# A change to a kernel

A Trainium2 kernel in raw Bass. Each change is traced through the code before it is run; then its result is given, and at the end why.

## The inputs

From the reference program:

~~~python
kernel_name = 'mk_macaron_d1_jaxref_r8_d968ab'
_drawn_inputs = setup_inputs
def setup_inputs(seed: int=0):
    np.random.seed(seed)
    _w = jnp.asarray
    def _L0_attn_setup():
        import jax, jax.numpy as jnp
        import numpy as np
        D_MODEL = 128
        N_HEADS = 4
        N_KV_HEADS = 2
        HEAD_DIM = D_MODEL // N_HEADS
        N_REP = N_HEADS // N_KV_HEADS
        EPS_RMS = 1e-06
        EPS_NORM = 1e-12
        def _rmsnorm(x, w):
            var = jnp.mean(jnp.square(x), axis=-1, keepdims=True)
            return x * jax.lax.rsqrt(var + EPS_RMS) * w
        def _l2norm(x):
            n = jnp.sqrt(jnp.sum(jnp.square(x), axis=-1, keepdims=True))
            return x / jnp.maximum(n, EPS_NORM)
        key = jax.random.key(seed)
        ks = jax.random.split(key, 8)
        B, L = (2, 512)
        s = 0.02
        return {'x': jax.random.normal(ks[0], (B, L, D_MODEL), dtype=jnp.float32), 'norm_w': jnp.ones((D_MODEL,), dtype=jnp.float32), 'Wq': jax.random.normal(ks[1], (D_MODEL, N_HEADS * HEAD_DIM), dtype=jnp.float32) * s, 'Wk': jax.random.normal(ks[2], (D_MODEL, N_KV_HEADS * HEAD_DIM), dtype=jnp.float32) * s, 'Wv': jax.random.normal(ks[3], (D_MODEL, N_KV_HEADS * HEAD_DIM), dtype=jnp.float32) * s, 'Wo': jax.random.normal(ks[4], (N_HEADS * HEAD_DIM, D_MODEL), dtype=jnp.float32) * s, 'gate': jnp.asarray(0.1, dtype=jnp.float32), 'log_temperature': jnp.asarray(np.log(10.0), dtype=jnp.float32)}
    _L0_attn_in = _L0_attn_setup()
    def _L0_ffn_setup():
        import jax, jax.numpy as jnp
        import numpy as np
        DIM = 128
        HIDDEN = 384
        SCALE = 1.0 / 127.0
        def _dequant(w_int, dtype):
            return w_int.astype(dtype) * jnp.asarray(SCALE, dtype)
        key = jax.random.key(seed)
        k_x, k_g, k_u, k_d = jax.random.split(key, 4)
        x = jax.random.normal(k_x, (4, 256, DIM), dtype=jnp.float32)
        w_gate = jax.random.randint(k_g, (HIDDEN, DIM), -127, 128, dtype=jnp.int32)
        w_up = jax.random.randint(k_u, (HIDDEN, DIM), -127, 128, dtype=jnp.int32)
        w_down = jax.random.randint(k_d, (DIM, HIDDEN), -127, 128, dtype=jnp.int32)
        return {'x': x, 'w_gate': w_gate, 'w_up': w_up, 'w_down': w_down}
    _L0_ffn_in = _L0_ffn_setup()
    _d = {'L0_attn_x': _L0_attn_in['x'], 'L0_attn_norm_w': _L0_attn_in['norm_w'], 'L0_attn_Wq': _L0_attn_in['Wq'], 'L0_attn_Wk': _L0_attn_in['Wk'], 'L0_attn_Wv': _L0_attn_in['Wv'], 'L0_attn_Wo': _L0_attn_in['Wo'], 'L0_attn_gate': _L0_attn_in['gate'], 'L0_attn_log_temperature': _L0_attn_in['log_temperature'], 'L0_ffn_w_gate': _L0_ffn_in['w_gate'], 'L0_ffn_w_up': _L0_ffn_in['w_up'], 'L0_ffn_w_down': _L0_ffn_in['w_down']}
    _x0 = _d['L0_attn_x']
    _d['L0_attn_x'] = jax.random.normal(jax.random.fold_in(jax.random.key(seed), 1), (8, 1024, 128), dtype=_x0.dtype)
    del _x0
    return _d
def setup_inputs(seed=0):
    import zlib
    import numpy as np
    out = dict(_drawn_inputs(seed))
    spreads = {'L0_attn_norm_w': (1.0, 0.6)}
    factors = {'L0_attn_Wq': 64.0, 'L0_attn_Wk': 64.0, 'L0_attn_Wv': 64.0, 'L0_attn_Wo': 64.0}
    for name, (base, spread) in spreads.items():
        noise = np.random.default_rng([zlib.crc32(name.encode()), seed]).standard_normal(out[name].shape)
        drawn = base * np.exp(spread * noise) if base else spread * noise
        out[name] = jnp.asarray(drawn.astype(out[name].dtype))
    for name, factor in factors.items():
        out[name] = (out[name] * factor).astype(out[name].dtype)
    return out
~~~

## The kernel

This version passes the check below.

~~~python
import concourse.bass as bass
from concourse import mybir
from contextlib import ExitStack
dt = mybir.dt
ALU = mybir.AluOpType
ACT = mybir.ActivationFunctionType
AXX = mybir.AxisListType.X
def macaron_kernel(nc, x, norm_w, wq, wk, wv, wo, gate, log_temp, w_gate, w_up, w_down, out):
    f32, f16, bf16, i32 = dt.float32, dt.float16, dt.bfloat16, dt.int32
    P = 128
    B, L, D = x.shape
    HID = w_gate.shape[0]
    NJ = HID // P
    DQ, DK = wq.shape[1], wk.shape[1]
    HD = 32
    NH, NKV = DQ // HD, DK // HD
    NQK = NH + NKV
    TPC = 4
    CH = TPC * P
    NT = B * L // P
    NC = NT // TPC
    TPB = L // P
    QCS = L // CH
    LN_EPS, RMS_EPS, L2_MIN = 1e-5, 1e-6, 1e-12
    QSCALE = 64.0
    MASKED = -3e38
    xt = x.rearrange("b l d -> (b l) d").rearrange("(t p) d -> p t d", p=P)
    ot = out.rearrange("b l d -> (b l) d").rearrange("(t p) d -> p t d", p=P)
    ctx = ExitStack()
    with ctx:
        def sb(name, shape, d=f32):
            return ctx.enter_context(nc.sbuf_tensor(name, shape, d))
        def sem(name):
            return ctx.enter_context(nc.semaphore(name))
        X = sb("X", [P, NT, D])
        ident16 = sb("ident16", [P, P], f16)
        ident32 = sb("ident32", [P, P])
        causal = sb("causal", [P, P], bf16)
        ones32 = sb("ones32", [P, HD])
        eps_ln = sb("eps_ln", [P, TPC])
        eps_rms = sb("eps_rms", [P, TPC])
        one = sb("one", [P, TPC])
        nhalf = sb("nhalf", [P, TPC * NQK])
        w_int = sb("w_int", [P, 3 * NJ, P], i32)
        w_flt = sb("w_flt", [P, 3 * NJ, P])
        w_nat = sb("w_nat", [P, 2, 3 * NJ, P], f16)
        WT = sb("WT", [P, 2, 3 * NJ, P], f16)
        qkvo = sb("qkvo", [P, DQ + 2 * DK + D])
        QKVO = sb("QKVO", [P, 2, DQ + 2 * DK + D], f16)
        NQKV = DQ + 2 * DK
        normw = sb("normw", [P, 1])
        colmax = sb("colmax", [P, 4])
        m4 = sb("m4", [4, 4])
        pw = sb("pw", [P, 4])
        ipw = sb("ipw", [P, 4])
        lomax = sb("lomax", [P, 1])
        lo1 = sb("lo1", [1, 1])
        loflag = sb("loflag", [1, 1], i32)
        k_silu = sb("k_silu", [P, 1])
        k_isilu = sb("k_isilu", [P, 1])
        k_ffn = sb("k_ffn", [P, 1])
        k_lim = sb("k_lim", [P, 1])
        k_exp = sb("k_exp", [P, 1])
        k_wo = sb("k_wo", [P, 1])
        gate_t = sb("gate_t", [P, 1])
        lt_t = sb("lt_t", [P, 1])
        bns = sb("bns", [P, TPC, 6])
        MV = [sb(f"MV{i}", [P, TPC, 2]) for i in range(2)]
        RS = [sb(f"RS{i}", [P, TPC]) for i in range(2)]
        XN = [sb(f"XN{i}", [P, TPC, P]) for i in range(2)]
        XS = [sb(f"XS{i}", [P, 2, TPC, P], f16) for i in range(2)]
        XT = [sb(f"XT{i}", [P, 2, CH], f16) for i in range(2)]
        SG = [sb(f"SG{i}", [P, CH]) for i in range(NJ)]
        H = [sb(f"H{i}", [P, CH]) for i in range(NJ)]
        HH = [sb(f"HH{i}", [P, NJ, CH], f16) for i in range(2)]
        HL = [sb(f"HL{i}", [P, NJ, CH], f16) for i in range(2)]
        rv = [sb(f"rv{i}", [P, TPC]) for i in range(2)]
        RMS = [sb(f"RMS{i}", [P, TPC]) for i in range(2)]
        A1 = [sb(f"A1{i}", [P, TPC]) for i in range(2)]
        B1 = [sb(f"B1{i}", [P, TPC]) for i in range(2)]
        SQ = sb("SQ", [P, TPC, NQK * HD])
        SS = [sb(f"SS{i}", [P, TPC, NQK]) for i in range(2)]
        R = [sb(f"R{i}", [P, TPC, NQK]) for i in range(2)]
        QN = [sb(f"QN{i}", [P, TPC, NQK, HD]) for i in range(2)]
        ST = [sb(f"ST{i}", [P, TPC, NQK, 4, HD], f16) for i in range(2)]
        QT = [sb(f"QT{i}", [P, NH, L], f16) for i in range(2)]
        KT = [sb(f"KT{i}", [P, NKV, L], f16) for i in range(2)]
        V = [sb(f"V{i}", [P, TPB, NQKV]) for i in range(2)]
        PT = [sb(f"PT{i}", [P, NH, CH]) for i in range(2)]
        PVS = sb("PVS", [P, 2, CH])
        RD = sb("RD", [P, CH])
        bridge = sb("bridge", [P, 1])
        ON = sb("ON", [P, CH])
        OH = sb("OH", [P, CH], f16)
        OL = sb("OL", [P, CH], f16)
        bank = [ctx.enter_context(nc.psum_tensor(f"bank{i}", [P, 2, CH], f32)) for i in range(4)]
        GU = bank[0:NJ]
        XP = bank[3][:, 0, :].bitcast(f16).rearrange("p (s n) -> p s n", s=2)
        DN = bank[3][:, 1, :].rearrange("p (t d) -> p t d", t=TPC)
        SP_ = bank[0:2]
        PVD = bank[2][:, :, :]
        MB = [bank[3][:, i, :] for i in range(2)]
        s_xl = [sem(f"s_xl{i}") for i in range(2)]
        s_xin = [sem(f"s_xin{i}") for i in range(2)]
        (s_w, s_wo_in, s_one, s_wready, s_wprep, s_wt, s_wpe, s_kact, s_const) = [sem("s_" + n) for n in (
            "w", "wo_in", "one", "wready", "wprep", "wt", "wpe", "kact", "const")]
        (s_stat, s_rstd, s_xn, s_xh, s_xp, s_xt, s_gu, s_silu, s_h, s_hh, s_hl, s_dn,
         s_res, s_out) = [sem("s_" + n) for n in (
            "stat", "rstd", "xn", "xh", "xp", "xt", "gu", "silu", "h", "hh", "hl", "dn",
            "res", "out")]
        (a_stat, a_rstd, a_coef, a_xn, a_y, a_xh, a_xl, a_sq, a_ss, a_r, a_qn, a_hi, a_h2, a_lo, a_full,
         a_free, a_cp, a_s, a_exp, a_pv, a_pvc, a_rd, a_on, a_oh, a_ol) = [sem("a_" + n) for n in (
            "stat", "rstd", "coef", "xn", "y", "xh", "xl", "sq", "ss", "r", "qn", "hi", "h2", "lo",
            "full", "free", "cp", "s", "exp", "pv", "pvc", "rd", "on", "oh", "ol")]
        block = ctx.enter_context(nc.Block())
        def drive(eng, step, n, head, tail):
            for i in range(head):
                step(i, i)
            with eng.Fori(0, (n - head - tail) // 2) as it:
                for u in range(2):
                    step(head + u, it * 2 + (head + u))
            for i in range(n - tail, n):
                step(i, i)
        def tiles(c):
            return X[:, bass.ds(c * TPC, TPC), :] if not isinstance(c, int) else \
                X[:, c * TPC:(c + 1) * TPC, :]
        def tile(c, t):
            if isinstance(c, int):
                return X[:, c * TPC + t, :]
            return X[:, bass.ds(c * TPC + t, 1), :].rearrange("p t d -> p (t d)")
        def ffn_x_lo(e, k, c, ph):
            e.wait_ge(s_xh, c + NC * ph + 1)
            e.tensor_tensor(XS[k % 2][:, 1, :, :], XN[k % 2][:, :, :], XS[k % 2][:, 0, :, :],
                            ALU.subtract).then_inc(s_xl[k % 2], 2)
        def ffn_dve(e, ph):
            def stats(k, c):
                if ph == 0:
                    e.wait_ge(s_xin[k % 2], (c - k % 2) * 8 + 16)
                g = c + NC * ph
                if k >= 1 or ph:
                    e.wait_ge(s_stat, 2 * g)
                for t in range(TPC):
                    i = e.bn_stats(bns[:, t, :], tile(c, t))
                i.then_inc(s_stat, 1)
            def aggregate(k, c):
                for t in range(TPC):
                    i = e.bn_aggr(MV[k % 2][:, t, :], bns[:, t, :])
                i.then_inc(s_stat, 1)
            def normalise(k, c):
                g = c + NC * ph
                e.wait_ge(s_rstd, 2 * g + 2)
                if k >= 2 or ph:
                    e.wait_ge(s_xl[k % 2], g - k % 2)
                for t in range(TPC):
                    i = e.tensor_scalar(XN[k % 2][:, t, :], tile(c, t), MV[k % 2][:, t, 0:1],
                                        RS[k % 2][:, t:t + 1], ALU.subtract, ALU.mult)
                i.then_inc(s_xn, 1)
            def hidden(k, c, j):
                n = (c + NC * ph) * NJ + j
                e.wait_ge(s_silu, n + 1)
                if k >= 1 or ph:
                    e.wait_ge(s_hh, n - NJ + 1)
                    e.wait_ge(s_hl, n - NJ + 1)
                e.scalar_tensor_tensor(H[j][:, :], SG[j][:, :], k_isilu[:, 0:1], GU[j][:, 1, :],
                                       ALU.mult, ALU.mult).then_inc(s_h, 1)
            def residual(k, c):
                e.wait_ge(s_dn, c + NC * ph + 1)
                e.scalar_tensor_tensor(tiles(c), DN, k_ffn[:, 0:1], tiles(c),
                                       ALU.mult, ALU.add).then_inc(s_res, 1)
            def step(k, c):
                if k + 3 < NC:
                    e.wait_ge(s_stat, 2 * (c + 3 + NC * ph) + 1)
                if k + 2 < NC:
                    normalise(k + 2, c + 2)
                if k + 3 < NC:
                    aggregate(k + 3, c + 3)
                hidden(k, c, 0)
                hidden(k, c, 1)
                if k + 2 < NC and k % 2:
                    ffn_x_lo(e, k + 2, c + 2, ph)
                hidden(k, c, 2)
                if k + 4 < NC:
                    stats(k + 4, c + 4)
                if k >= 1:
                    residual(k - 1, c - 1)
            for c in range(4):
                stats(c, c)
                if c < 3:
                    e.wait_ge(s_stat, 2 * (c + NC * ph) + 1)
                    aggregate(c, c)
                if c < 2:
                    normalise(c, c)
                if c == 1:
                    ffn_x_lo(e, c, c, ph)
            drive(e, step, NC, 4, 4)
            residual(NC - 1, NC - 1)
        def ffn_pool(e, ph):
            def rstd(k, c):
                g = c + NC * ph
                e.wait_ge(s_stat, 2 * g + 2)
                if k >= 2 or ph:
                    e.wait_ge(s_xn, g - 1)
                e.tensor_tensor(RS[k % 2][:, :], MV[k % 2][:, :, 1], eps_ln[:, :], ALU.add)\
                    .then_inc(s_rstd, 1)
                e.wait_ge(s_rstd, 2 * g + 1)
                e.tensor_tensor(RS[k % 2][:, :], RS[k % 2][:, :], nhalf[:, 0:TPC], ALU.pow)\
                    .then_inc(s_rstd, 1)
            def h_lo(k, c, j):
                n = (c + NC * ph) * NJ + j
                e.wait_ge(s_hh, n + 1)
                e.tensor_tensor(HL[k % 2][:, j, :], H[j][:, :], HH[k % 2][:, j, :],
                                ALU.subtract).then_inc(s_hl, 1)
            def step(k, c):
                if k >= 1:
                    h_lo(k - 1, c - 1, 1)
                    h_lo(k - 1, c - 1, 2)
                if k + 2 < NC and not k % 2:
                    ffn_x_lo(e, k + 2, c + 2, ph)
                if k + 3 < NC:
                    rstd(k + 3, c + 3)
                h_lo(k, c, 0)
            for c in range(3):
                rstd(c, c)
                if c == 0:
                    ffn_x_lo(e, c, c, ph)
            drive(e, step, NC, 4, 4)
            h_lo(NC - 1, NC - 1, 1)
            h_lo(NC - 1, NC - 1, 2)
        def ffn_act(e, ph):
            def x_hi(k, c):
                g = c + NC * ph
                e.wait_ge(s_xn, g + 1)
                if k >= 2 or ph:
                    e.wait_ge(s_xp, g - 1)
                e.activation(XS[k % 2][:, 0, :, :], XN[k % 2][:, :, :], ACT.Copy).then_inc(s_xh, 1)
            def xt_out(k, c):
                e.wait_ge(s_xp, c + NC * ph + 1)
                e.activation(XT[k % 2][:, :, :], XP, ACT.Copy).then_inc(s_xt, 1)
            def silu(k, c, j):
                n = (c + NC * ph) * NJ + j
                e.wait_ge(s_gu, n + 1)
                if k >= 1 or ph:
                    e.wait_ge(s_h, n - NJ + 1)
                e.activation(SG[j][:, :], GU[j][:, 0, :], ACT.Silu, scale=k_silu[:, 0:1])\
                    .then_inc(s_silu, 1)
            def h_hi(k, c, j):
                n = (c + NC * ph) * NJ + j
                e.wait_ge(s_h, n + 1)
                if j == 0 and (k >= 2 or ph):
                    e.wait_ge(s_dn, c + NC * ph - 1)
                e.activation(HH[k % 2][:, j, :], H[j][:, :], ACT.Copy)\
                    .then_inc(s_hh, 1)
            def step(k, c):
                if k >= 1:
                    h_hi(k - 1, c - 1, 2)
                silu(k, c, 0)
                if k + 2 < NC:
                    x_hi(k + 2, c + 2)
                silu(k, c, 1)
                if k + 1 < NC:
                    xt_out(k + 1, c + 1)
                h_hi(k, c, 0)
                silu(k, c, 2)
                h_hi(k, c, 1)
            for c in range(2):
                x_hi(c, c)
            xt_out(0, 0)
            drive(e, step, NC, 4, 4)
            h_hi(NC - 1, NC - 1, 2)
        def ffn_pe(e, ph, low):
            def x_t(k, c):
                g = c + NC * ph
                e.wait_ge(s_xl[k % 2], g - k % 2 + 2)
                if k >= 1 or ph:
                    e.wait_ge(s_xt, g)
                for part in range(2):
                    for t in range(TPC):
                        i = e.transpose(XP[:, part, t * P:(t + 1) * P], XS[k % 2][:, part, t, :],
                                        ident16[:, :])
                i.then_inc(s_xp, 1)
            def gate_up(k, c, j):
                n = (c + NC * ph) * NJ + j
                if j == 0:
                    e.wait_ge(s_xt, c + NC * ph + 1)
                if k >= 1 or ph:
                    e.wait_ge(s_h, n - NJ + 1)
                for w in range(2):
                    passes = [(0, 0), (0, 1)] + [(1, 0)] * low
                    for a, (wp, xp) in enumerate(passes):
                        i = e.matmul(GU[j][:, w, :], WT[:, wp, w * NJ + j, :], XT[k % 2][:, xp, :],
                                     start=a == 0, stop=a == len(passes) - 1)
                i.then_inc(s_gu, 1)
            def down(k, c):
                g = c + NC * ph
                e.wait_ge(s_hl, (g + 1) * NJ)
                if k >= 1 or ph:
                    e.wait_ge(s_res, g)
                for t in range(TPC):
                    passes = [(hp, wp, j) for hp, wp in [(0, 0), (1, 0)] + [(0, 1)] * low
                              for j in range(NJ)]
                    for a, (hp, wp, j) in enumerate(passes):
                        i = e.matmul(DN[:, t, :],
                                     (HH, HL)[hp][k % 2][:, j, t * P:(t + 1) * P],
                                     WT[:, wp, 2 * NJ + j, :], start=a == 0,
                                     stop=a == len(passes) - 1)
                i.then_inc(s_dn, 1)
            def step(k, c):
                for j in range(NJ):
                    gate_up(k, c, j)
                    if j == 0 and k + 1 < NC:
                        x_t(k + 1, c + 1)
                if k >= 1:
                    down(k - 1, c - 1)
            x_t(0, 0)
            drive(e, step, NC, 4, 4)
            down(NC - 1, NC - 1)
        groups = [(qc, i) for qc in range(QCS) for i in range(TPC * (qc + 1))]
        NG = len(groups)
        G0 = TPC
        USES = {0: [("x", 0), ("x", 1)], 1: [("qkv", 0, 0), ("qkv", 0, 1)],
                2: [("qkv", 1, 0), ("qkv", 1, 1)], 3: [("wo", 1)],
                7: [("t", 0, 0), ("t", 0, 1)], 8: [("t", 0, 2), ("wo", 0)],
                10: [("t", 1, 0), ("t", 1, 1)], 11: [("t", 1, 2)]}
        FIRST = [("x", 0), ("x", 1)] + [("qkv", h, c) for h in range(2) for c in range(2)] + \
                [("t", h, j) for h in range(2) for j in range(3)]
        def uses_in(k, g):
            return [u for u in USES.get(g, [])
                    if not (u[0] != "wo" and k == B - 1) and not (u == ("wo", 1) and k == 0)]
        seq = [(None, u) for u in FIRST] + [(k, u) for k in range(B) for g in range(NG)
                                            for u in uses_in(k, g)] + [(B, ("wo", 1))]
        reads = {a_cp: 0, a_free: 0}
        USE = {}
        for n, (k, u) in enumerate(seq):
            s = a_cp if u[0] == "qkv" else a_free
            reads[s] += 1
            USE[k, u] = (n, s, reads[s])
        PER = {a_cp: 4, a_free: 10, a_full: 14}
        def at_batch(s, k, b, v):
            return v if k is None or isinstance(b, int) else v + (b - k) * PER[s]
        def await_full(e, k, b, u):
            n = USE[k, u][0]
            e.wait_ge(a_full, at_batch(a_full, k, b, n + 1))
            return MB[n % 2]
        def await_read(e, k, b, u):
            n, s, v = USE[k, u]
            e.wait_ge(s, at_batch(s, k, b, v))
        def width(g):
            qc, i = groups[g]
            return CH - max(0, i - TPC * qc) * P
        def att_pe(e):
            def scores(k, b, g, hp):
                qc, i = groups[g]
                n = width(g)
                q0 = (qc + 1) * CH - n
                G = b * NG + g
                if k * NG + g >= 1:
                    e.wait_ge(a_exp, 2 * G + hp - 1)
                if hp == 0 and i == 0:
                    u = ("t", qc, 2)
                    await_read(e, *((k - 1, b - 1) if k else (None, None)), u)
                diag = i >= TPC * qc
                for h in range(2):
                    o = SP_[hp][:, h, 0:n]
                    i_ = e.matmul(o, KT[k % 2][:, hp, i * P:(i + 1) * P],
                                  QT[k % 2][:, 2 * hp + h, q0:q0 + n], start=True, stop=True)
                if diag:
                    for h in range(2):
                        i_ = e.matmul(SP_[hp][:, h, 0:P], ident16[:, :], causal[:, :], start=False,
                                      stop=True, skip_group_check=True)
                i_.then_inc(a_s, 1)
            def weigh(k, b, g):
                qc, i = groups[g]
                n = width(g)
                G = b * NG + g
                e.wait_ge(a_exp, 2 * G + 2)
                if i == 0 and k * QCS + qc >= 1:
                    e.wait_ge(a_pvc, b * QCS + qc)
                done = i >= TPC * qc
                for h in range(NH):
                    v0 = DQ + DK + HD * (h // 2)
                    e.matmul(PVD[HD * h:HD * h + HD, 0, CH - n:CH], V[k % 2][:, i, v0:v0 + HD],
                             PT[g % 2][:, h, 0:n], start=i == 0, stop=done, skip_group_check=True)
                for h in range(NH):
                    i_ = e.matmul(PVD[HD * h:HD * h + HD, 1, CH - n:CH], ones32[:, :],
                                  PT[g % 2][:, h, 0:n], start=i == 0, stop=done,
                                  skip_group_check=True)
                i_.then_inc(a_pv, 1)
            def use(k, b, u):
                rb = 0 if k is None else b + 1 if u[0] != "wo" else b - u[1]
                n = USE[k, u][0]
                q = n % 2
                if n >= 2:
                    pk, pu = seq[n - 2]
                    if k is None or isinstance(b, int):
                        await_read(e, pk, pk, pu)
                    else:
                        await_read(e, pk, b + (pk - k), pu)
                m16 = MB[q].bitcast(f16)
                if u[0] == "x":
                    half = u[1]
                    e.wait_ge(a_xl, rb * 2 + half + 1)
                    for part in range(2):
                        for t in range(TPC):
                            i_ = e.transpose(m16[:, (part * TPC + t) * P:(part * TPC + t + 1) * P],
                                             XS[half][:, part, t, :], ident16[:, :])
                elif u[0] == "qkv":
                    half = u[1]
                    await_read(e, k, b, ("x", half))
                    for t in range(2):
                        tt = 2 * u[2] + t
                        for a, (xp, wp) in enumerate([(0, 0), (1, 0), (0, 1)]):
                            i_ = e.matmul(MB[q][:, t * NQKV:(t + 1) * NQKV],
                                          XT[half][:, xp, tt * P:(tt + 1) * P],
                                          QKVO[:, wp, 0:NQKV], start=a == 0, stop=a == 2)
                elif u[0] == "t":
                    e.wait_ge(a_lo, rb * 2 + u[1] + 1)
                    e.wait_ge(a_h2, rb * 2 + u[1] + 1)
                    for h in range(2):
                        for t in range(TPC):
                            i_ = e.transpose(
                                m16[:, (h * TPC + t) * P:(h * TPC + t + 1) * P],
                                ST[u[1]][:, t, 2 * u[2] + h, :, :].rearrange("p s d -> p (s d)"),
                                ident16[:, :])
                else:
                    e.wait_ge(a_ol, rb * 2 + u[1] + 1)
                    for t in range(TPC):
                        for a, (o_, wp) in enumerate([(OH, 0), (OL, 0), (OH, 1)]):
                            i_ = e.matmul(MB[q][:, t * P:(t + 1) * P], o_[:, t * P:(t + 1) * P],
                                          QKVO[:, wp, NQKV:], start=a == 0, stop=a == 2)
                i_.then_inc(a_full, 1)
            for u in FIRST:
                use(None, None, u)
            scores(0, 0, 0, 0)
            scores(0, 0, 0, 1)
            def step(k, b):
                for g in range(NG):
                    if g + 1 < NG:
                        scores(k, b, g + 1, 0)
                        scores(k, b, g + 1, 1)
                    elif k + 1 < B:
                        scores(k + 1, b + 1, 0, 0)
                        scores(k + 1, b + 1, 0, 1)
                    weigh(k, b, g)
                    for u in uses_in(k, g):
                        use(k, b, u)
            drive(e, step, B, 1, 3)
            use(B, B, ("wo", 1))
        def att_act(e):
            def exps(k, b, g):
                n = width(g)
                G = b * NG + g
                for hp in range(2):
                    e.wait_ge(a_s, 2 * G + hp + 1)
                    if hp == 0 and k * NG + g >= 2:
                        e.wait_ge(a_pv, G - 1)
                    e.activation(PT[g % 2][:, 2 * hp:2 * hp + 2, 0:n], SP_[hp][:, :, 0:n], ACT.Exp,
                                 scale=k_exp[:, 0:1]).then_inc(a_exp, 1)
            def x_hi(m, half, k, b):
                e.wait_ge(a_xn, m + 1)
                if m is not half:
                    await_full(e, k, b, ("x", half))
                e.activation(XS[half][:, 0, :, :], XN[half][:, :, :], ACT.Copy).then_inc(a_xh, 1)
            def qkv_out(kk, m, k, b, half):
                for c in range(2):
                    src = await_full(e, k, b, ("qkv", half, c))
                    t0 = half * TPC + 2 * c
                    e.activation(V[kk % 2][:, t0:t0 + 2, :], src.rearrange("p (t n) -> p t n", t=2),
                                 ACT.Copy).then_inc(a_cp, 1)
                await_read(e, k, b, ("qkv", half, 1))
                t0 = half * TPC
                if not (isinstance(m, int) and m < 1):
                    e.wait_ge(a_ss, 2 * m - 1)
                e.activation(SQ[:, :, :], V[kk % 2][:, t0:t0 + TPC, 0:DQ + DK], ACT.Square)\
                    .then_inc(a_sq, 1)
            def stack_hi(m, half):
                e.wait_ge(a_qn, m + 1)
                e.activation(ST[half][:, :, :, 0, :], QN[half][:, :, :, :], ACT.Copy).then_inc(a_hi, 1)
            def o_hi(m):
                e.wait_ge(a_on, m + 1)
                e.activation(OH[:, :], ON[:, :], ACT.Copy).then_inc(a_oh, 1)
            def pv_out(m, G, first=False):
                e.wait_ge(a_pv, G)
                if not first:
                    e.wait_ge(a_on, m)
                e.activation(PVS[:, :, :], PVD, ACT.Copy).then_inc(a_pvc, 1)
            for half in range(2):
                x_hi(half, half, None, None)
            for half in range(2):
                qkv_out(0, half, None, None, half)
            for half in range(2):
                stack_hi(half, half)
            for half in range(2):
                x_hi(2 + half, half, None, None)
            exps(0, 0, 0)
            def step(k, b):
                m0 = 2 * (b + 1)
                for g in range(NG):
                    if g == 0 and k >= 1:
                        pv_out(b * 2 - 1, b * NG)
                    if g == G0:
                        pv_out(b * 2, b * NG + G0, k == 0)
                    if g + 1 < NG:
                        exps(k, b, g + 1)
                    elif k + 1 < B:
                        exps(k + 1, b + 1, 0)
                    if g == 2 and k >= 1:
                        o_hi(b * 2 - 1)
                    if g == 6:
                        o_hi(b * 2)
                    if k + 1 < B:
                        if g in (1, 2):
                            qkv_out(k + 1, m0 + (g == 2), k, b, int(g == 2))
                        if g in (5, 7):
                            stack_hi(m0 + (g == 7), int(g == 7))
                    if k + 2 < B and g in (9, 10):
                        x_hi(m0 + 2 + (g == 10), int(g == 10), k, b)
            drive(e, step, B, 1, 3)
            pv_out(B * 2 - 1, B * NG)
            o_hi(B * 2 - 1)
        def att_pool(e):
            def rstds(m, half):
                e.wait_ge(a_stat, 2 * m + 2)
                if not (isinstance(m, int) and m < 2):
                    e.wait_ge(a_y, m - 1)
                e.tensor_tensor(rv[half][:, :], MV[half][:, :, 1], eps_ln[:, :], ALU.add).then_inc(a_coef, 1)
                e.wait_ge(a_coef, 5 * m + 1)
                e.tensor_tensor(RMS[half][:, :], rv[half][:, :], eps_rms[:, :], ALU.mult).then_inc(a_coef, 1)
                e.wait_ge(a_coef, 5 * m + 2)
                e.tensor_tensor(RMS[half][:, :], RMS[half][:, :], MV[half][:, :, 1], ALU.add)
                e.tensor_tensor(rv[half][:, :], rv[half][:, :], nhalf[:, 0:TPC], ALU.pow).then_inc(a_coef, 1)
                e.wait_ge(a_coef, 5 * m + 3)
                e.tensor_tensor(RMS[half][:, :], RMS[half][:, :], nhalf[:, 0:TPC], ALU.pow).then_inc(a_rstd, 1)
                e.tensor_tensor(A1[half][:, :], rv[half][:, :], one[:, :], ALU.add).then_inc(a_coef, 1)
                e.tensor_tensor(B1[half][:, :], rv[half][:, :], MV[half][:, :, 0], ALU.mult).then_inc(a_coef, 1)
            def x_lo(m, half):
                e.wait_ge(a_xh, m + 1)
                e.tensor_tensor(XS[half][:, 1, :, :], XN[half][:, :, :], XS[half][:, 0, :, :],
                                ALU.subtract).then_inc(a_xl, 1)
            def norms(m, half):
                e.wait_ge(a_ss, 2 * m + 2)
                if not (isinstance(m, int) and m < 2):
                    e.wait_ge(a_qn, m - 1)
                e.tensor_tensor(R[half][:, :, :], SS[half][:, :, :],
                                nhalf[:, :].rearrange("p (t h) -> p t h", t=TPC), ALU.pow)\
                    .then_inc(a_r, 1)
            def stack_lo(m, half):
                e.wait_ge(a_hi, m + 1)
                e.tensor_tensor(ST[half][:, :, 0:NH, 2, :], QN[half][:, :, 0:NH, :],
                                ST[half][:, :, 0:NH, 0, :], ALU.subtract)
                e.tensor_tensor(ST[half][:, :, NH:NQK, 1, :], QN[half][:, :, NH:NQK, :],
                                ST[half][:, :, NH:NQK, 0, :], ALU.subtract).then_inc(a_lo, 1)
            def o_lo(m):
                e.wait_ge(a_oh, m + 1)
                e.tensor_tensor(OL[:, :], ON[:, :], OH[:, :], ALU.subtract).then_inc(a_ol, 1)
            for half in range(2):
                rstds(half, half)
                x_lo(half, half)
            norms(0, 0)
            norms(1, 1)
            stack_lo(0, 0)
            stack_lo(1, 1)
            for half in range(2):
                rstds(2 + half, half)
                x_lo(2 + half, half)
            def step(k, b):
                m0 = 2 * (b + 1)
                nxt = k + 1 < B
                if k >= 1:
                    o_lo(b * 2 - 1)
                if nxt:
                    norms(m0, 0)
                    norms(m0 + 1, 1)
                    stack_lo(m0, 0)
                o_lo(b * 2)
                if k + 2 < B:
                    rstds(m0 + 2, 0)
                if nxt:
                    stack_lo(m0 + 1, 1)
                if k + 2 < B:
                    rstds(m0 + 3, 1)
                    x_lo(m0 + 2, 0)
                    x_lo(m0 + 3, 1)
            drive(e, step, B, 1, 3)
            o_lo(B * 2 - 1)
        def att_dve(e):
            def stats(m, c, half):
                if not (isinstance(m, int) and m < 2):
                    e.wait_ge(a_coef, 5 * m - 5)
                if not (isinstance(m, int) and m < 1):
                    e.wait_ge(a_stat, 2 * m)
                for t in range(TPC):
                    i = e.bn_stats(bns[:, t, :], tile(c, t))
                i.then_inc(a_stat, 1)
                e.wait_ge(a_stat, 2 * m + 1)
                e.memset(bridge[:, :], 0.0)
                for t in range(TPC):
                    i = e.bn_aggr(MV[half][:, t, :], bns[:, t, :])
                i.then_inc(a_stat, 1)
            def normalise(m, c, half):
                e.wait_ge(a_rstd, m + 1)
                if not (isinstance(m, int) and m < 2):
                    e.wait_ge(a_xl, m - 1)
                for t in range(TPC):
                    i = e.tensor_scalar(XN[half][:, t, :], tile(c, t), MV[half][:, t, 0:1],
                                        RMS[half][:, t:t + 1], ALU.subtract, ALU.mult)
                i.then_inc(a_xn, 1)
            def add_norm(m, c, half):
                e.wait_ge(a_coef, 5 * m + 5)
                e.wait_ge(a_xn, m + 1)
                for t in range(TPC):
                    i = e.tensor_scalar(tile(c, t), tile(c, t), A1[half][:, t:t + 1], B1[half][:, t:t + 1],
                                        ALU.mult, ALU.subtract)
                i.then_inc(a_y, 1)
            def xt_out(k, b, half):
                src = await_full(e, k, b, ("x", half))
                e.tensor_copy(XT[half][:, :, :], src.bitcast(f16).rearrange("p (s n) -> p s n", s=2))\
                    .then_inc(a_free, 1)
            def sums(m, half):
                e.wait_ge(a_sq, m + 1)
                if not (isinstance(m, int) and m < 2):
                    e.wait_ge(a_r, m - 1)
                e.tensor_reduce(SS[half][:, :, :], SQ[:, :, :].rearrange("p t (h d) -> p t h d", d=HD),
                                AXX, ALU.add).then_inc(a_ss, 1)
                e.wait_ge(a_ss, 2 * m + 1)
                e.tensor_scalar(SS[half][:, :, :], SS[half][:, :, :], 1.0 / (QSCALE * QSCALE), k_lim[:, 0:1],
                                ALU.mult, ALU.max).then_inc(a_ss, 1)
            def unit(kk, m, half):
                e.wait_ge(a_r, m + 1)
                if not (isinstance(m, int) and m < 2):
                    e.wait_ge(a_lo, m - 1)
                t0 = half * TPC
                e.tensor_tensor(
                    QN[half][:, :, :, :],
                    V[kk % 2][:, t0:t0 + TPC, 0:DQ + DK].rearrange("p t (h d) -> p t h d", d=HD),
                    R[half][:, :, :].unsqueeze(3).to_broadcast([P, TPC, NQK, HD]), ALU.mult)\
                    .then_inc(a_qn, 1)
            def stack_hi2(m, half):
                e.wait_ge(a_hi, m + 1)
                e.tensor_copy(ST[half][:, :, 0:NH, 1, :], ST[half][:, :, 0:NH, 0, :])
                e.tensor_copy(ST[half][:, :, NH:NQK, 2, :], ST[half][:, :, NH:NQK, 0, :]).then_inc(a_h2, 1)
            def t_out(kk, k, b, half, j):
                src = await_full(e, k, b, ("t", half, j)).bitcast(f16)
                src = src.rearrange("p (h n) -> p h n", h=2)
                cols = slice(half * CH, half * CH + CH)
                dst = QT[kk % 2][:, 2 * j:2 * j + 2, cols] if j < 2 else KT[kk % 2][:, :, cols]
                e.tensor_copy(dst, src).then_inc(a_free, 1)
            def o_norm(m, first=False):
                e.wait_ge(a_pvc, m + 1)
                if not first:
                    e.wait_ge(a_ol, m)
                e.reciprocal(RD[:, :], PVS[:, 1, :]).then_inc(a_rd, 1)
                e.wait_ge(a_rd, m + 1)
                e.tensor_tensor(ON[:, :], PVS[:, 0, :], RD[:, :], ALU.mult).then_inc(a_on, 1)
            def wo_out(k, b, u, c):
                src = await_full(e, k, b, u).rearrange("p (t d) -> p t d", t=TPC)
                e.scalar_tensor_tensor(tiles(c), src, k_wo[:, 0:1], tiles(c), ALU.mult, ALU.add)\
                    .then_inc(a_free, 1)
            for half in range(2):
                stats(half, half, half)
                normalise(half, half, half)
                add_norm(half, half, half)
            for half in range(2):
                xt_out(None, None, half)
            sums(0, 0)
            sums(1, 1)
            for half in range(2):
                unit(0, half, half)
                stack_hi2(half, half)
                for j in range(3):
                    t_out(0, None, None, half, j)
            for half in range(2):
                stats(2 + half, 2 + half, half)
                normalise(2 + half, 2 + half, half)
                add_norm(2 + half, 2 + half, half)
            def step(k, b):
                m0 = (b + 1) * 2
                nxt = k + 1 < B
                if nxt:
                    xt_out(k, b, 0)
                    xt_out(k, b, 1)
                if k >= 1:
                    o_norm(b * 2 - 1)
                if nxt:
                    sums(m0, 0)
                    sums(m0 + 1, 1)
                if k >= 1:
                    wo_out(k, b, ("wo", 1), b * 2 - 1)
                if nxt:
                    unit(k + 1, m0, 0)
                o_norm(b * 2, k == 0)
                if nxt:
                    stack_hi2(m0, 0)
                    if k + 2 < B:
                        stats(m0 + 2, m0 + 2, 0)
                    unit(k + 1, m0 + 1, 1)
                    if k + 2 < B:
                        stats(m0 + 3, m0 + 3, 1)
                    stack_hi2(m0 + 1, 1)
                    for j in range(3):
                        t_out(k + 1, k, b, 0, j)
                    if k + 2 < B:
                        normalise(m0 + 2, m0 + 2, 0)
                wo_out(k, b, ("wo", 0), b * 2)
                if k + 2 < B:
                    normalise(m0 + 3, m0 + 3, 1)
                if nxt:
                    for j in range(3):
                        t_out(k + 1, k, b, 1, j)
                if k + 2 < B:
                    add_norm(m0 + 2, m0 + 2, 0)
                    add_norm(m0 + 3, m0 + 3, 1)
            drive(e, step, B, 1, 3)
            o_norm(B * 2 - 1)
            wo_out(B, B, ("wo", 1), B * 2 - 1)
        def at(v):
            return [[0, P], [1, 1]]
        @block.sync
        def _(e):
            e.dma_start(X[:, 0:TPC, :], xt[:, 0:TPC, :]).then_inc(s_xin[0], 16)
            e.dma_start(w_int[:, 0:NJ, :], w_gate.rearrange("(j p) d -> p j d", p=P)).then_inc(s_w, 16)
            e.dma_start(w_int[:, NJ:2 * NJ, :], w_up.rearrange("(j p) d -> p j d", p=P))\
                .then_inc(s_w, 16)
            e.dma_start(w_int[:, 2 * NJ:3 * NJ, :], w_down.rearrange("d (j p) -> d j p", p=P))\
                .then_inc(s_w, 16)
            e.dma_start(X[:, TPC:2 * TPC, :], xt[:, TPC:2 * TPC, :]).then_inc(s_xin[1], 16)
            for c in range(2, NC):
                e.wait_ge(s_xin[c % 2], (c // 2) * 16)
                e.dma_start(X[:, c * TPC:(c + 1) * TPC, :], xt[:, c * TPC:(c + 1) * TPC, :])\
                    .then_inc(s_xin[c % 2], 16)
            for c in range(NC):
                e.wait_ge(s_res, NC + c + 1)
                e.dma_start(ot[:, c * TPC:(c + 1) * TPC, :], X[:, c * TPC:(c + 1) * TPC, :])\
                    .then_inc(s_out, 16)
            e.wait_ge(s_out, NC * 16)
        @block.gpsimd
        def _(e):
            e.memset(ident16[:, :], 0.0)
            e.memset(ident32[:, :], 0.0)
            e.memset(causal[:, :], 0.0)
            e.memset(ones32[:, :], 1.0)
            e.memset(nhalf[:, :], -0.5)
            e.memset(eps_ln[:, :], LN_EPS)
            e.memset(eps_rms[:, :], RMS_EPS)
            e.memset(one[:, :], 1.0)
            e.memset(ST[0][:, :, :, 3, :], 0.0)
            e.memset(ST[1][:, :, :, 3, :], 0.0).then_inc(s_const, 1)
            e.wait_ge(s_const, 1)
            e.memset(ST[0][:, :, NH:NQK, 3, 0:1], 1.0)
            e.memset(ST[1][:, :, NH:NQK, 3, 0:1], 1.0)
            for m in (ident16, ident32):
                e.affine_select(out=m[:, :], in_=m[:, :], compare_op=ALU.not_equal, fill=1.0, base=0,
                                pattern=[[-1, P]], channel_multiplier=1)
            e.affine_select(out=causal[:, :], in_=causal[:, :], compare_op=ALU.is_ge, fill=MASKED,
                            base=0, pattern=[[1, P]], channel_multiplier=-1).then_inc(s_const, 1)
            ffn_pool(e, 0)
            att_pool(e)
            ffn_pool(e, 1)
        @block.scalar
        def _(e):
            e.dma_start(qkvo[:, 0:DQ], wq).then_inc(s_wo_in, 16)
            e.dma_start(qkvo[:, DQ:DQ + DK], wk).then_inc(s_wo_in, 16)
            e.dma_start(qkvo[:, DQ + DK:NQKV], wv).then_inc(s_wo_in, 16)
            e.dma_start(qkvo[:, NQKV:], wo).then_inc(s_wo_in, 16)
            e.dma_start(normw[:, :], norm_w.rearrange("(p a) -> p a", a=1)).then_inc(s_wo_in, 16)
            e.dma_start(gate_t[:, :], bass.AP(gate.tensor, 0, at(0))).then_inc(s_wo_in, 16)
            e.dma_start(lt_t[:, :], bass.AP(log_temp.tensor, 0, at(0))).then_inc(s_wo_in, 16)
            e.wait_ge(s_wo_in, 7 * 16)
            e.activation(k_exp[:, :], lt_t[:, :], ACT.Exp).then_inc(s_kact, 1)
            e.wait_ge(s_wready, 1)
            ffn_act(e, 0)
            att_act(e)
            ffn_act(e, 1)
        @block.vector
        def _(e):
            n = [0]
            def link(i):
                n[0] += 1
                i.then_inc(s_one, 1)
                e.wait_ge(s_one, n[0])
            e.wait_ge(s_w, 3 * 16)
            link(e.tensor_copy(w_flt[:, :, :], w_int[:, :, :]))
            e.tensor_reduce(colmax[:, 0:1], w_flt[:, 0:2 * NJ, :].rearrange("p a b -> p (a b)"), AXX,
                            ALU.max, apply_absolute_value=True)
            e.tensor_reduce(colmax[:, 1:2], w_flt[:, 2 * NJ:, :].rearrange("p a b -> p (a b)"), AXX,
                            ALU.max, apply_absolute_value=True)
            e.wait_ge(s_wo_in, 7 * 16)
            link(e.tensor_scalar(qkvo[:, 0:NQKV], qkvo[:, 0:NQKV], normw[:, 0:1], None, ALU.mult))
            e.tensor_reduce(colmax[:, 2:3], qkvo[:, 0:NQKV], AXX, ALU.max, apply_absolute_value=True)
            e.tensor_reduce(colmax[:, 3:4], qkvo[:, NQKV:], AXX, ALU.max, apply_absolute_value=True)\
                .then_inc(s_wprep, 1)
            e.wait_ge(s_wpe, 1)
            link(e.tensor_reduce(m4[:, 0:1], bank[0][0:4, 0, 0:P], AXX, ALU.max))
            link(e.tensor_scalar(m4[:, 1:2], m4[:, 0:1], 1e-30, None, ALU.max))
            link(e.tensor_scalar(m4[:, 2:3].bitcast(i32), m4[:, 1:2].bitcast(i32), 0x7f800000, None,
                                 ALU.bitwise_and))
            e.tensor_scalar(m4[:, 3:4], m4[:, 2:3], 2.0, None, ALU.mult).then_inc(s_wprep, 1)
            e.wait_ge(s_wpe, 2)
            link(e.tensor_copy(pw[:, :], bank[1][:, 0, 0:4]))
            link(e.tensor_scalar(ipw[:, :].bitcast(i32), pw[:, :].bitcast(i32), -1.0,
                                 float(0x7f000000), ALU.mult, ALU.add))
            link(e.tensor_scalar(w_flt[:, 0:2 * NJ, :], w_flt[:, 0:2 * NJ, :], ipw[:, 0:1], None,
                                 ALU.mult))
            link(e.tensor_scalar(w_flt[:, 2 * NJ:, :], w_flt[:, 2 * NJ:, :], ipw[:, 1:2], None,
                                 ALU.mult))
            link(e.tensor_copy(w_nat[:, 0, :, :], w_flt[:, :, :]))
            link(e.tensor_tensor(w_nat[:, 1, :, :], w_flt[:, :, :], w_nat[:, 0, :, :], ALU.subtract))
            e.tensor_reduce(lomax[:, :], w_nat[:, 1, :, :].rearrange("p a b -> p (a b)"), AXX,
                            ALU.max, apply_absolute_value=True).then_inc(s_wprep, 1)
            e.wait_ge(s_wpe, 3)
            link(e.tensor_reduce(lo1[:, :], bank[1][0:1, 1, 0:P], AXX, ALU.max))
            e.tensor_scalar(loflag[:, :], lo1[:, :], 0.0, None, ALU.is_gt).then_inc(s_wprep, 1)
            w16 = WT[:, :, :, :].rearrange("p s j n -> p (s j) n")
            for r in range(3):
                e.wait_ge(s_wpe, 4 + r)
                lo, hi = 8 * r, min(8 * r + 8, 6 * NJ)
                src = bank[2 + r // 2][:, r % 2, :].bitcast(f16).rearrange("p (j n) -> p j n", n=P)
                e.tensor_copy(w16[:, lo:hi, :], src[:, 0:hi - lo, :])
            link(e.tensor_scalar(qkvo[:, 0:NQKV], qkvo[:, 0:NQKV], ipw[:, 2:3], None, ALU.mult))
            link(e.tensor_scalar(qkvo[:, NQKV:], qkvo[:, NQKV:], ipw[:, 3:4], None, ALU.mult))
            link(e.tensor_copy(QKVO[:, 0, :], qkvo[:, :]))
            link(e.tensor_tensor(QKVO[:, 1, :], qkvo[:, :], QKVO[:, 0, :], ALU.subtract))
            link(e.tensor_scalar(k_silu[:, :], pw[:, 0:1], 1.0 / 127.0, None, ALU.mult))
            link(e.reciprocal(k_isilu[:, :], k_silu[:, :]))
            link(e.tensor_scalar(k_ffn[:, :], k_silu[:, :], k_silu[:, 0:1], 0.5 / 127.0, ALU.mult,
                                 ALU.mult))
            link(e.tensor_scalar(k_ffn[:, :], k_ffn[:, :], pw[:, 1:2], None, ALU.mult))
            link(e.tensor_scalar(k_lim[:, :], ipw[:, 2:3], ipw[:, 2:3], None, ALU.mult))
            link(e.tensor_scalar(k_lim[:, :], k_lim[:, :], (L2_MIN / QSCALE) ** 2, 1e-37, ALU.mult,
                                 ALU.max))
            link(e.tensor_scalar(k_wo[:, :], gate_t[:, :], pw[:, 2:3], pw[:, 3:4], ALU.mult, ALU.mult))
            e.wait_ge(s_kact, 1)
            e.tensor_scalar(k_exp[:, :], k_exp[:, :], 1.0 / (QSCALE * QSCALE), None, ALU.mult)\
                .then_inc(s_wready, 1)
            e.wait_ge(s_const, 2)
            ffn_dve(e, 0)
            att_dve(e)
            ffn_dve(e, 1)
        @block.tensor
        def _(e):
            e.wait_ge(s_const, 2)
            e.wait_ge(s_wprep, 1)
            e.matmul(bank[0][0:4, 0, 0:P], colmax[:, :], ident32[:, :], is_transpose=True,
                     start=True, stop=True).then_inc(s_wpe, 1)
            e.wait_ge(s_wprep, 2)
            e.matmul(bank[1][:, 0, 0:4], m4[:, 3:4].to_broadcast([4, P]), ident32[0:4, 0:4],
                     start=True, stop=True).then_inc(s_wpe, 1)
            e.wait_ge(s_wprep, 3)
            e.matmul(bank[1][0:1, 1, 0:P], lomax[:, :], ident32[:, :], is_transpose=True,
                     start=True, stop=True).then_inc(s_wpe, 1)
            blocks = [(s, j) for s in range(2) for j in range(3 * NJ)]
            for r in range(3):
                dst = bank[2 + r // 2][:, r % 2, :].bitcast(f16)
                for a, (s, j) in enumerate(blocks[8 * r:8 * r + 8]):
                    i = e.transpose(dst[:, a * P:(a + 1) * P], w_nat[:, s, j, :], ident16[:, :])
                i.then_inc(s_wpe, 1)
            e.wait_ge(s_wready, 1)
            low = e.value_load(loflag[0:1, 0:1], min_val=0, max_val=1)
            def ffn(ph):
                with e.If(low > 0):
                    ffn_pe(e, ph, 1)
                with e.Else():
                    ffn_pe(e, ph, 0)
            ffn(0)
            e.wait_ge(s_res, NC)
            att_pe(e)
            await_read(e, B, B, ("wo", 1))
            ffn(1)
_INS = ["L0_attn_x", "L0_attn_norm_w", "L0_attn_Wq", "L0_attn_Wk", "L0_attn_Wv", "L0_attn_Wo",
        "L0_attn_gate", "L0_attn_log_temperature", "L0_ffn_w_gate", "L0_ffn_w_up", "L0_ffn_w_down"]
def kernel(**inputs):
    import numpy as _np
    import concourse.bacc as _bacc
    from concourse.bass_utils import run_bass_kernel_spmd as _run
    nc = _bacc.Bacc("TRN2", target_bir_lowering=False, num_devices=1)
    arrays, args = {}, []
    for name in _INS:
        a = _np.ascontiguousarray(inputs[name])
        if a.ndim == 0:
            a = a.reshape(1)
        arrays[f"in_{name}"] = a
        args.append(nc.dram_tensor(f"in_{name}", a.shape, mybir.dt.from_np(a.dtype),
                                   kind="ExternalInput").ap())
    shape = arrays["in_L0_attn_x"].shape
    args.append(nc.dram_tensor("result", shape, mybir.dt.float32, kind="ExternalOutput").ap())
    macaron_kernel(nc, *args)
    r = _run(nc, [arrays], core_ids=[0])
    return r.results[0]["result"]
~~~

## The check

Each version is built for the chip and then run in the instruction-level simulator with its race detector on. The run must end, and the outputs must be finite and agree with the reference within bounds. A version can fail by a data race, a semaphore race, a deadlock, NaN or inf, wrong values, a read of memory that it has not written, or a refusal by the build. The simulator fills memory that was never written with NaN and refuses most reads of bytes that still belong to an earlier tile.

## Change 1, to the kernel above

~~~diff
--- before.py
+++ after.py
@@ -168,21 +168,21 @@
                 e.scalar_tensor_tensor(tiles(c), DN, k_ffn[:, 0:1], tiles(c),
                                        ALU.mult, ALU.add).then_inc(s_res, 1)
             def step(k, c):
+                hidden(k, c, 0)
+                if k >= 2:
+                    residual(k - 2, c - 2)
                 if k + 3 < NC:
                     e.wait_ge(s_stat, 2 * (c + 3 + NC * ph) + 1)
                 if k + 2 < NC:
                     normalise(k + 2, c + 2)
                 if k + 3 < NC:
                     aggregate(k + 3, c + 3)
-                hidden(k, c, 0)
                 hidden(k, c, 1)
-                if k + 2 < NC and k % 2:
-                    ffn_x_lo(e, k + 2, c + 2, ph)
+                if k + 1 < NC and not k % 2:
+                    ffn_x_lo(e, k + 1, c + 1, ph)
                 hidden(k, c, 2)
                 if k + 4 < NC:
                     stats(k + 4, c + 4)
-                if k >= 1:
-                    residual(k - 1, c - 1)
             for c in range(4):
                 stats(c, c)
                 if c < 3:
@@ -190,9 +190,8 @@
                     aggregate(c, c)
                 if c < 2:
                     normalise(c, c)
-                if c == 1:
-                    ffn_x_lo(e, c, c, ph)
             drive(e, step, NC, 4, 4)
+            residual(NC - 2, NC - 2)
             residual(NC - 1, NC - 1)
         def ffn_pool(e, ph):
             def rstd(k, c):
@@ -214,8 +213,8 @@
                 if k >= 1:
                     h_lo(k - 1, c - 1, 1)
                     h_lo(k - 1, c - 1, 2)
-                if k + 2 < NC and not k % 2:
-                    ffn_x_lo(e, k + 2, c + 2, ph)
+                if k + 1 < NC and k % 2:
+                    ffn_x_lo(e, k + 1, c + 1, ph)
                 if k + 3 < NC:
                     rstd(k + 3, c + 3)
                 h_lo(k, c, 0)
@@ -254,14 +253,14 @@
                 if k >= 1:
                     h_hi(k - 1, c - 1, 2)
                 silu(k, c, 0)
+                silu(k, c, 1)
+                h_hi(k, c, 0)
+                if k + 1 < NC:
+                    xt_out(k + 1, c + 1)
+                silu(k, c, 2)
+                h_hi(k, c, 1)
                 if k + 2 < NC:
                     x_hi(k + 2, c + 2)
-                silu(k, c, 1)
-                if k + 1 < NC:
-                    xt_out(k + 1, c + 1)
-                h_hi(k, c, 0)
-                silu(k, c, 2)
-                h_hi(k, c, 1)
             for c in range(2):
                 x_hi(c, c)
             xt_out(0, 0)
~~~

### Trace

1. Diff hunks in order.
 - `ffn_dve` `step`: `hidden(k, c, 0)` moves first. `residual` becomes `residual(k - 2, c - 2)` under `k >= 2`, right after it (DN, X, `s_dn`, `s_res`). `ffn_x_lo` becomes chunk k+1 under `not k % 2`, still after `hidden(k, c, 1)` (XN, XS, `s_xh`, `s_xl`).
 - `ffn_dve` prologue: the `c == 1` call of `ffn_x_lo` goes. The tail gains `residual(NC - 2, NC - 2)`.
 - `ffn_pool` `step`: `ffn_x_lo` becomes chunk k+1 under `k % 2`.
 - `ffn_act` `step`: new order silu 0, silu 1, h_hi 0, xt_out(k+1), silu 2, h_hi 1, x_hi(k+2).
 - `ffn_pe` is untouched.

2. Sizes: B=8, L=1024, so NT = 64, NC = 16, NJ = 3. `drive(e, step, NC, 4, 4)` runs k = 0..3 straight, four loop trips of two steps with k = 4, 5, then k = 12..15.

3. Does every chunk still receive its low part exactly once? DVE at k = 0, 2, ..., 14 makes chunks 1, 3, ..., 15. Pool makes chunk 0 in its prologue and, at k = 1, 3, ..., 13, chunks 2, 4, ..., 14. The last pool candidate, k = 15, fails `k + 1 < NC`. Each of `s_xl[0]` and `s_xl[1]` keeps one incrementing engine, by 2 each time. Coverage and counts close.

4. Residual coverage: steps k = 2..15 make residuals 0..13, and the tail makes 14 and 15. Each waits `s_dn >= c + NC*ph + 1` with its own shifted c, and `s_res` still counts 16 per phase. PE `down(k-1)` waits `s_res >= k-1`, that is, residuals 0..k-2. Residual k-2 is issued on DVE in step k after `hidden(k, c, 0)`, which needs only gate_up(k, 0), and PE issues that before down(k-1). Residual k-2 itself needs down(k-2), issued at the end of PE step k-1. No cycle arises from this move alone.

5. Does `hidden(k, c, 0)` in first place hold anything up? At k=0 it waits `s_silu >= 1`. ACT issues silu(0,0) after x_hi(0), x_hi(1) and xt_out(0). x_hi(1) needs normalise(1), which is in the DVE prologue. xt_out(0) needs x_t(0), which needs `s_xl[0] >= 2` from the pool prologue call for chunk 0. gate_up(0,0) needs `s_xt >= 1`. All of these are available, so hidden(0,0) is released. Then normalise(2) waits `s_rstd >= 6` and `s_xl[0] >= 2`; pool `rstd(2)` waits `s_stat >= 6` and `s_xn >= 1`, both met by the prologue. `aggregate(3)` needs `s_stat >= 7`, met by `stats(3)`.

6. Who now supplies chunk 1's low part before PE needs it? PE `step(0, 0)` runs gate_up(0,0), then, because of `if j == 0 and k + 1 < NC: x_t(k + 1, c + 1)`, x_t(1), and only then gate_up(0,1). x_t(1) opens with `e.wait_ge(s_xl[k % 2], g - k % 2 + 2)`; with k = g = 1 that is `s_xl[1] >= 2`. In phase 0 `s_xl[1]` starts at 0.

7. The only increment of `s_xl[1]` to 2 comes from `ffn_x_lo` with k = 1. The prologue call that made it is deleted. The pool calls touch only chunk 0 and even chunks, so they raise only `s_xl[0]`. The remaining call is in DVE step 0: `if k + 1 < NC and not k % 2: ffn_x_lo(e, k + 1, c + 1, ph)`, placed after `hidden(k, c, 1)`.

8. Can hidden(0,1) pass before x_t(1)? It waits `s_silu >= 2` (n = 1). The second increment of `s_silu` comes from ACT silu(0,1), which waits `e.wait_ge(s_gu, n + 1)`, that is, `s_gu >= 2`. The second increment of `s_gu` comes from gate_up(0,1). That matmul lies behind x_t(1) in the PE stream. The stream blocks at a wait; the reordering the Trainium skill gives TensorE is only a pull-ahead of LDWEIGHTS, while matmuls start and complete in program order, so gate_up(0,1) cannot overtake the blocked transposes.

9. The cycle, then: PE x_t(1) waits for `s_xl[1] >= 2`; that needs DVE ffn_x_lo(1), behind hidden(0,1); that needs ACT silu(0,1); that needs PE gate_up(0,1), behind x_t(1). The `low` branch choice does not alter it, since both branches call the same `step`.

10. Is there a side supply from the ACT order? silu(0,1) now comes directly after silu(0,0), so ACT waits on `s_gu >= 2` earlier than anything else of use. Moving xt_out or x_hi cannot help: neither increments `s_xl` or `s_gu`. In the old code chunk 1 was made in the prologue, and later odd chunk k+2 was made a full step ahead, so this wait was always met one step early; the new placement makes it in the same step, on the wrong side of hidden(k, 1).

11. The same shape stands at every even k, for instance k=4: x_t(5) needs DVE ffn_x_lo(5) after hidden(4,1), which needs gate_up(4,1) after x_t(5). The odd-k pool calls need h_lo(k-1, 1) and h_lo(k-1, 2) first, which depend on the previous chunk, and their own `s_xh` wait for x_hi(k+1), issued at the end of ACT step k-1, so those would run; the fault sits in the DVE half.

12. Could a race appear before the stop? Up to the stop, the new accesses are normalise(2) over XN[0], guarded by `s_xl[0] >= 2`, which itself follows `s_xh`, and aggregate(3) over MV[1]; its earlier reader normalise(1) sits on the same engine ahead of several later DVE instructions, with hidden(0,0)'s wait on `s_silu >= 1` between. Chunk 1's XS low part is never read early, because x_t(1) is still waiting. No new operand or allocation exists for the build to refuse.

13. Weighing: the cycle in steps 6 to 9 uses only semaphore counts and program order and holds on every schedule, in the first step of phase 0. No earlier fault was found. The forecast is a hang with PE, DVE and ACT waiting on one another.

Verdict before the run: it deadlocks (chance of passing: 2 in 100).

### Result

The version deadlocked.

~~~text
DeadlockException: Deadlock detected!
simulate(): machine quiescent with 14 timeline(s) still parked — deadlock:
  Core 0: DVE waits for ACT, ACT waits for PE, PE waits for DVE.
  The program has branches, so an instruction said to be still to come may never run.
  Core 0: DVE is stuck at I-2354 (TensorScalarPtr, kernel.py:164): s_silu (Sem120) is 1 and must be >= 2. ACT I-870 (Activation, kernel.py:243) would add 1, but ACT is stuck at it; 58 more instructions would add to it.
  Core 0: ACT is stuck at I-870 (Activation, kernel.py:243): s_gu (Sem119) is 1 and must be
~~~

## Trying a fix

Step 9 already found it. DVE at I-2354 (kernel.py:164) is `hidden(0, 0, 1)`, with `s_silu` 1 of 2; ACT I-870 (kernel.py:243) is `silu(0, 0, 1)`, with `s_gu` at 1; the message is cut there. PE likely stands at chunk 1's `s_xl[1] >= 2`.

~~~diff
--- before.py
+++ after.py
@@ -178,7 +178,7 @@
                 if k + 3 < NC:
                     aggregate(k + 3, c + 3)
-                hidden(k, c, 1)
                 if k + 1 < NC and not k % 2:
                     ffn_x_lo(e, k + 1, c + 1, ph)
+                hidden(k, c, 1)
                 hidden(k, c, 2)
                 if k + 4 < NC:
~~~

Before `hidden(k, c, 1)`, `ffn_x_lo` needs only `x_hi(k + 1)`, issued in ACT's prologue or at the end of its step k-1, so `x_t(k + 1)` is released before `gate_up(k, c, 1)` is needed. That `x_hi` also waits for `x_t(k - 1)`, which guards the old XS data. Counts and owners of `s_xl` stay. The remaining risk is a later fault that the stop hid, in the delayed residuals or at the phase changes; none was found. Chance of passing: 93 in 100.

The patched version passed the check.

The run confirms that issuing chunk k+1's low part before `hidden(k, c, 1)` ends the deadlock; the patched version was not run on a chip. The patch cures the fault. The moved call raises only `s_xl`, so the pass also bears out that PE stood at that wait. At even k, `hidden(k, c, 1)` now queues behind the subtraction and its `s_xh` wait. In the forecast, "needs only" holds for that wait alone: `hidden(k, c, 0)`, `residual(k - 2, c - 2)`, `normalise(k + 2, c + 2)` and `aggregate(k + 3, c + 3)` stand ahead on DVE, and none of them depends on work that PE queues behind `x_t(k + 1)`. By the code, directly after the residual would serve too; that was not run.

## Why change 1 failed

The deciding rule is that a wait holds back everything later in its engine's stream. The Trainium skill's TensorE page keeps MATMULs in program order, lets only LDWEIGHTS be pulled ahead and gives ScalarE and VectorE strict FIFO queues, so a chip is expected to hang too; no chip run is shown. Before the change, odd chunks got their low part in the prologue or one step early, ahead of the transposes that wait for it.

The trace in hindsight. Steps 6 to 9 decided it, and the message confirms the ring of engines and the two counts it prints. It ends before the value that `s_gu` must reach and before PE's own wait; those come from the code. Steps 4 and 12 are incomplete. Step 4 says that `hidden(k, c, 0)` "needs only gate_up(k, 0)", but it also waits on `s_hh` and `s_hl` for `h_hi` and `h_lo` of block 0 of chunk k-1; neither depends on `down(k - 1)`, so the step's conclusion stands. Step 12 names for `aggregate(3)` only "its earlier reader normalise(1)": pool `rstd(1)` also reads `MV[1]`, though `normalise(1)`'s wait `s_rstd >= 4` covers it. That the branches of `low` need not be told apart follows from the code, since both run the same `step`; the runs do not test it.

To carry over. When a producer call is moved later in its engine's stream, within a step or across steps, follow the consumer's wait on the other engine and check that nothing now ahead of the producer depends on work queued behind that consumer.
